# A change to a kernel

A Trainium2 kernel in raw Bass. Each change is traced through the code before it is run; then its result is given, and at the end why.

## The inputs

From the reference program:

~~~python
kernel_name = 'mk_prb_d1_jaxref_r4_513f70'
~~~

The reference program's inputs, by name, type and shape:

~~~text
L0_attn_x: float32 [1, 2048, 512]
L0_attn_slope_rate: float32 [16, 1, 1]
L0_attn_W_qkvu: float32 [2048, 512]
L0_attn_W_out: float32 [512, 512]
L0_ffn_w_router: float32 [512]
L0_ffn_wq: float32 [512, 2048]
L0_ffn_bq: float32 [2048]
L0_ffn_wk: float32 [512, 1024]
L0_ffn_bk: float32 [1024]
L0_ffn_wv: float32 [512, 1024]
L0_ffn_bv: float32 [1024]
L0_ffn_wo: float32 [2048, 512]
L0_ffn_w_gate: float32 [512, 2048]
L0_ffn_w_up: float32 [512, 2048]
L0_ffn_w_down: float32 [2048, 512]
L0_ffn_ln1_w: float32 [512]
L0_ffn_ln2_w: float32 [512]
~~~

## The kernel

This version passes the check below. Parts that the changes do not touch are left out, as marked.

~~~python
import math
import concourse.bass as bass
from concourse import mybir
from contextlib import ExitStack
P = 128
N_TOK, DM = 2048, 512
NH, DH = 16, 32
NK = DM // P
GROUP = 256
G = N_TOK // GROUP
CH = GROUP // P
N_TILES = N_TOK // P
SEL = N_TOK // 8
NS = SEL // P
FH, FKV, FD = 16, 8, 128
NPROJ = 8
PER_SLOT = NPROJ // CH
XT_AHEAD = 4
NX, NXN, NXR, NUO = 4, 4, 3, 3
KB = 1024
def build(nc, x, xT, WT, WoT, s_hid, s_head, w_router, wq, bq, wk, bk, wv, bv, wo, w_gate, w_up,
          w_down, ln1, ln2, rope, scores, ln_all, xn_all, uo_all, out):
    f32, f32r, bf16, i32 = mybir.dt.float32, mybir.dt.float32r, mybir.dt.bfloat16, mybir.dt.int32
    ALU, ACT = mybir.AluOpType, mybir.ActivationFunctionType
    V, S, T, Q = nc.vector, nc.scalar, nc.tensor, nc.gpsimd
    x_t = x.rearrange("(n p) d -> n p d", p=P)
    xT_t = xT.rearrange("(n p) d -> n p d", p=P)
    xn_t = xn_all.rearrange("(n p) d -> n p d", p=P)
    out_t = out.rearrange("(n p) d -> n p d", p=P)
# ... lines 30 to 33 left out
    with ctx:
        start_of_sbuf, end_of_sbuf = nc.sbuf_base + 31 & ~31, nc.sbuf_usable_end
        def at(name, kb, shape, dt=f32):
            offset = start_of_sbuf + int(kb * KB)
            size = math.prod(shape[1:]) * (2 if dt == bf16 else 4)
            assert offset + size <= end_of_sbuf, name
            return nc.alloc_sbuf_tensor_at(name, shape, dt, offset=offset)
        W_SPLIT = {q: tuple(at(f"W{q}{part}", 16 * n + 8 * i, [P, NK, DM], f32r) for i, part in enumerate("hl"))
# ... lines 42 to 46 left out
        KR = at("KR", 64, [P, FKV, SEL])
        x1, delta = (at(n, kb, [P, NS, DM]) for n, kb in (("x1", 64), ("delta", 68)))
        KT, QT, VT, UT = ([at(f"{n}{p}", 80 + 16 * p + 4 * i, [P, CH, DM] if n == "VT" else [P, NK, GROUP]) for p in range(2)]
# ... lines 50 to 53 left out
        QR = [at(f"QR{i}", kb, [P, 4, SEL]) for i, kb in enumerate((112, 158, 96, 104))]
        MTh, MTl = ([at(f"MT{i}{part}", kb, [P, 4, SEL], f32r) for i, kb in enumerate(homes)]
                    for part, homes in (("h", (112, 158, 96, 104)), ("l", (116, 162, 100, 108))))
        VA = [at(f"VA{i}", kb, [P, NS, DM]) for i, kb in enumerate((92, 120))]
        X = [at(f"X{i}", kb, [P, DM]) for i, kb in enumerate((120, 122, 124, 112))]
        XN = [at(f"XN{i}", kb, [P, DM]) for i, kb in enumerate((126, 128, 130, 212))]
        s_bc = at("s_bc", 120, [P, N_TOK])
        one_hot = at("one_hot", 120, [P, N_TILES, SEL], bf16)
        ties = at("ties", 128, [P, N_TOK], bf16)
        XA = at("XA", 132, [P, 2, NK, P])
        MR = at("MR", 154, [P, 2, 2 * P])
        hs = at("hs", 132, [P, NS, DM])
        marks = [at(f"marks{i}", 136 + 4 * i, [P, N_TOK], bf16) for i in range(2)]
        lag, ahead = (at(n, kb, [P, P]) for n, kb in (("lag", 136), ("ahead", 136.5)))
        score_rows = at("score_rows", 136, [N_TILES, P])
        dump = at("dump", 140, [P, DM])
        xsn = at("xsn", 136, [P, NS, DM])
        tab = at("tab", 140, [P, NS * 2 * FD])
        XR = [at(f"XR{i}", kb, [P, DM]) for i, kb in enumerate((140, 142, 190))]
        HTh, HTl = (at(n, kb, [P, NK, SEL], f32r) for n, kb in (("HTh", 144), ("HTl", 148)))
        CS = at("CS", 152, [P, 2, SEL])
        raw_out = at("raw_out", 144, [P, NK, DM])
        uoh, uol = ([at(f"{n}{i}", kb, [P, NK, P], f32r) for i, kb in enumerate(homes)]
                    for n, homes in (("uoh", (154, 132, 186)), ("uol", (156, 134, 188))))
        DEC, A = (at(n, kb, [P, NH, P]) for n, kb in (("DEC", 158), ("A", 166)))
        QD, KD = at("QD", 174, [P, NK, P]), at("KD", 176, [P, DM])
        qdec, sq = (at(n, kb, [P, NK, P]) for n, kb in (("qdec", 178), ("sq", 180)))
        state, state_dec = (at(n, kb, [P, NK, DH]) for n, kb in (("state", 184), ("state_dec", 186)))
        kdec = at("kdec", 182, [P, DM])
        uo = at("uo", 190, [P, 2, NK, P])
        park_l, park_h = (at(n, kb, [P, 2, NK, P], f32r) for n, kb in (("park_l", 190), ("park_h", 116)))
        sq_sum = at("sq_sum", 194.5, [P, P])
        SM, PR, PN = (at(n, kb, [P, 2, 3 * P]) for n, kb in (("SM", 166), ("PR", 169), ("PN", 172)))
        PT = at("PT", 175, [P, 2, 3 * P])
# ... lines 88 to 104 left out
        def col(n):
            taken[0] += n
            assert taken[0] <= 340
            return small[:, taken[0] - n:taken[0]]
        def cols2(n):
            return col(2 * n).rearrange("p (a b) -> p a b", a=2)
        mv, var_eps, gain, shift, ms_all, r_all = col(2 * N_TILES), *(col(N_TILES) for _ in range(5))
# ... lines 112 to 116 left out
        score_all, n_ge, n_gt, n_eq, rank, chosen, place, before = (col(N_TILES) for _ in range(8))
# ... lines 118 to 120 left out
        def wide(w):
            return lambda i: w.rearrange("(k p) n -> p k n", p=P)[:, :, i * DM:(i + 1) * DM]
        def tall(w):
            return lambda i: w.rearrange("(h p) n -> p h n", p=P)[:, 4 * i:4 * i + 4, :]
        source = {"K": wide(wk), "V": wide(wv), "Q": wide(wq), "O": tall(wo), "G": wide(w_gate), "U": wide(w_up),
                  "D": tall(w_down)}
        order = ["K0", "V0", "Q0", "V1", "Q1", "K1", "Q2", "O0", "Q3", "O1", "O2", "O3",
                 "G0", "U0", "G1", "U1", "D0", "G2", "U2", "D1", "G3", "U3", "D2", "D3"]
        block_of = {k: n for n, k in enumerate(order)}
        def halves(b):
            return whi[b % 3], wlo[b % 3]
        units = [("K0", 0), ("V0", 0), ("K0", 1), ("V0", 1), ("Q0", 0), ("V1", 0), ("Q0", 1), ("V1", 1)]
        units += [(k, p) for k in ("Q1", "K1", "Q2", "Q3") for p in range(2)]
        in_chunks = 8
        unit_of_step = {1: 8, 2: 9, 3: 10, 4: 11, 5: 12, 6: 13, 8: 14, 9: 15}
        PT_AT, PV_AT, WO_AT = 2, 3, 4
        STEPS = FH + WO_AT
        late_outs, last_outs = (10, 11, 12), (13, 14, 15)
        out_steps = [0, 2, 4, 5, 7, 10, 11, 12, 13, 14]
        out_at = {h: n for n, h in enumerate(out_steps)}
        bank_jobs = [("unit", u) for u in range(in_chunks)]
        for h in range(STEPS):
            bank_jobs += [("unit", unit_of_step[h])] if h in unit_of_step else []
            bank_jobs += [("out", out_at[h])] if h in out_at else []
        bank_jobs += [("out", N) for N in late_outs]
        def job_bank(kind, n):
            if kind == "out" and n in last_outs:
                return (B[4], B[5], B[0])[n - last_outs[0]]
            return B[2 + bank_jobs.index((kind, n)) % 2]
        def unit_needed(h):
            kv = h // (FH // FKV)
            return max(units.index((f"Q{h // 4}", h % 4 // 2)), units.index((f"K{kv // 4}", kv % 4 // 2))) + 1
        def unit_dst(u):
            k, p = units[u]
            i = int(k[1])
            if k[0] == "V":
                return VA[i][:, p, :]
            return QR[i][:, 2 * p:2 * p + 2, :] if k[0] == "Q" else KR[:, 4 * i + 2 * p:4 * i + 2 * p + 2, :]
        def value_bias(h):
            return bqkv[:, FKV + FH + h // (FH // FKV):FKV + FH + h // (FH // FKV) + 1]
        def kq_count(u):
            return sum(units[n][0][0] != "V" for n in range(u + 1))
        def value_count(u):
            return u + 1 - kq_count(u)
        hi_after = {2: "O0", 4: "Q3", 6: "O1", 8: "O2", 9: "O3", 12: "G0"}
        load_at = {0: "Q3", 1: "O1", 3: "O2", 5: "O3", 7: "G0", 9: "U0", 10: "G1", 13: "U1", 19: "D0"}
        def ln_tiles(N):
            return [M for M in (2 * N + 7, 2 * N + 8) if NXN <= M < N_TILES]
        RANK, CHOOSE, INDEX, HIDDEN = 6, 10, 11, 12
        def ranked(N, position):
            return 4 * (N - RANK) + position if RANK <= N < RANK + N_TILES // 4 else None
        psum = ctx.enter_context(nc.psum_tensor("banks", [P, 8, 512], f32))
        B = [psum[:, n, :] for n in (0, 7, 1, 2, 4, 3, 6, 5)]
# ... lines 174 to 176 left out
        def rms_bank(N):
            return pick_bank if N in (N_TILES - 3, N_TILES - 2) else out_bank
        def sum_of(j):
            return sums[:, j, :]
        def column_of(h):
            return (h % 4 + h // 4) % 4
        def by_row(h):
            return NK * (h % 4) + h // 4
        def xt_bank(M):
            return B[6] if M == 1 else turn_bank
        def proj_bank(tile):
            return B[{2: 0, 3: 1, 4: 4, 5: 7}.get(tile, 2 + tile % 2)]
        def tiles4(ap):
            return ap.rearrange("p (k m) -> p k m", k=4)
        def chunk(tiles, N):
            return tiles[N // CH % 2][:, :, N % CH * P:(N % CH + 1) * P]
        def sems(names):
            return [ctx.enter_context(nc.semaphore(n)) for n in names.split()]
        class Chain:
            def __init__(self, eng, done):
                self.eng, self.done, self.n = eng, done, 0
            def link(self, ins):
                self.n += 1
                ins.then_inc(self.done, 1)
                self.eng.wait_ge(self.done, self.n)
        x_in, xn_out = sems("x_in_0 x_in_1 x_in_2 x_in_3"), sems("xn_out_0 xn_out_1 xn_out_2 xn_out_3")
        ln_out, xt_sub, xt_ok = sems("ln_out_0 ln_out_1 ln_out_2 ln_out_3"), *sems("xt_sub xt_ok")
        xa_in, uo_out = (sems(f"{n}_even {n}_odd") for n in ("xa_in", "uo_out"))
        xr_in, stored, raw_in, ur_in = (sems(f"{n}_0 {n}_1 {n}_2") for n in ("xr_in", "stored", "raw_in", "ur_in"))
        shead_in, shid_in, wr_in, sbc_in, score_out = sems("shead_in shid_in wr_in sbc_in score_out")
        part_in, out_w_in = sems("part_in out_w_in")
        w_raw_k, w_raw_q = sems("w_k_0 w_k_1 w_k_2 w_k_3"), sems("w_q_0 w_q_1 w_q_2 w_q_3")
        w_raw = dict(zip("VU", sems("w_raw_v w_raw_u")))
        picked, scattered, base_out, sums_in = sems("picked scattered base_out sums_in")
        consts, iota_ok, masks_ok, tok_ok, lag_ok = sems("consts iota_ok masks_ok tok_ok lag_ok")
        decays_ok, dec_ok, causal_ok = sems("decays_ok dec_ok causal_ok")
        k_w_hi, k_w_lo, q_w_hi, q_w_lo, v_w_hi, v_w_lo = sems("k_w_hi k_w_lo q_w_hi q_w_lo v_w_hi v_w_lo")
        u_w_hi, u_w_lo, o_w_hi, o_w_lo = sems("u_w_hi u_w_lo o_w_hi o_w_lo")
        var_ok, rstd_ok, xn_ok, score_ok, gains_ok = sems("var_ok rstd_ok xn_ok score_ok gains_ok")
        xt_ps, xt_hi, xt_lo, proj_ps, proj_sb = sems("xt_ps xt_hi xt_lo proj_ps proj_sb")
        q_dec, kt_ps, k_dec = sems("q_dec kt_ps k_dec")
        s_ps, masked, inter_ps, kv_ps, pv_ps = sems("s_ps masked inter_ps kv_ps pv_ps")
        state_dk, state_ok, uo_ok, sq_ok, sum_sq, rms_ps, ms_ok, r_ok = sems(
            "state_dk state_ok uo_ok sq_ok sum_sq rms_ps ms_ok r_ok")
        uo_hi, uo_lo, out_ps, base_ok, final_ok = sems("uo_hi uo_lo out_ps base_ok final_ok")
        turned_ps, turned_ok, compared, tied, counted = sems("turned_ps turned_ok compared tied counted")
        rank_ok, cnt_ps, oh_ok, idx_ps, idx_ok, pick_read = sems("rank_ok cnt_ps oh_ok idx_ps idx_ok pick_read")
        dve_chain, pool_chain, state_zero = sems("dve_chain pool_chain state_zero")
        fw_hi, fw_lo = sems("fw_hi fw_lo")
        var_s_ok, r_s_ok, hs_ok, ht_ps, tab_ps = sems("var_s_ok r_s_ok hs_ok ht_ps tab_ps")
        cs_ok, ht_hi, ht_lo, sel_ok = sems("cs_ok ht_hi ht_lo sel_ok")
        unit_ps, unit_b, rope_ok, value_ok = sems("unit_ps unit_b rope_ok value_ok")
        sc_ps, sm_ok, exp_ok, pn_ok, pt_ps, pt_ok = sems("sc_ps sm_ok exp_ok pn_ok pt_ps pt_ok")
        sum_ok, ot_ps, ot_hi, ot_lo, wo_ps = sems("sum_ok ot_ps ot_hi ot_lo wo_ps")
        gate_exp, gate_ok = sems("gate_exp gate_ok")
        ao_ok, g_ps, u_ps, sg_ok, mt_ok, mt_hi, mt_lo = sems("ao_ok g_ps u_ps sg_ok mt_ok mt_hi mt_lo")
        down_ps, delta_ok = sems("down_ps delta_ok")
        def last_use(b):
            if b < 3:
                return proj_ps, NPROJ * (G - 1) + 2 * (b + 2)
            k, i = order[b - 3][0], int(order[b - 3][1])
            if k in "KVQ":
                return unit_ps, units.index((f"{k}{i}", 1)) + 1
            return {"O": (wo_ps, 4 * i + 4), "G": (g_ps, 2 * i + 2), "U": (u_ps, 2 * i + 2),
                    "D": (down_ps, i + 1)}[k]
        def proj_tiles(N):
            group = N // CH + 1
            return [NPROJ * group + PER_SLOT * (N % CH) + i for i in range(PER_SLOT)] if group < G else []
        def unit_at(N, position):
            return 4 * (N - (N_TILES - CH)) + position if N >= N_TILES - CH else None
# ... lines 247 to 249 left out
        def _(sp):
            def load_x(M):
                if M >= NX:
                    sp.wait_ge(xn_ok, M - NX + 1)
                sp.dma_start(X[M % NX][:], x_t[M]).then_inc(x_in[M % NX], 16)
            def store_xn(M):
                sp.wait_ge(xn_ok, M + 1)
                sp.dma_start(xn_t[M], XN[M % NXN][:]).then_inc(xn_out[M % NXN], 16)
            def store_ln(M):
                sp.wait_ge(rstd_ok, M + 1)
                sp.dma_start(ln_all[M].rearrange("(p t) -> p t", t=2), mv[:, M, :]).then_inc(ln_out[M % NXN], 16)
            def load_turned(M):
                if M >= NXN + 2:
                    sp.wait_ge(xt_lo, M - 1)
                sp.dma_start(XA[:, M % 2].rearrange("p k t -> p (k t)"), xT_t[M]).then_inc(xa_in[M % 2], 16)
                sp.wait_ge(ln_out[M % NXN], 16 * (M // NXN))
                sp.dma_start(MR[:, M % 2, :], ln_all[M].partition_broadcast(P)).then_inc(xa_in[M % 2], 16)
            def store_uo(N):
                sp.wait_ge(uo_lo, N + 1)
                for part, src in enumerate((park_h, park_l)):
                    sp.dma_start(uo_all[N, part], src[:, N % 2].bitcast(f32).rearrange("p k m -> p (k m)"))\
                        .then_inc(uo_out[N % 2], 16)
            def load_uo(N):
                if N == 0:
                    sp.wait_ge(xt_lo, N_TILES)
                elif N == 1:
                    sp.wait_ge(ht_ps, 2), sp.wait_ge(sel_ok, NS)
                elif N == 2:
                    sp.wait_ge(state_ok, N_TILES - 1)
                else:
                    sp.wait_ge(out_ps, N - NUO + 1)
                sp.wait_ge(uo_out[N % 2], 32 * (N // 2 + 1))
                for part, dst in enumerate((uoh, uol)):
                    sp.dma_start(dst[N % NUO][:].bitcast(f32).rearrange("p k m -> p (k m)"), uo_all[N, part])\
                        .then_inc(ur_in[N % NUO], 16)
            def load_x_again(N):
                if N < 2:
                    sp.wait_ge(tab_ps, 1)
                elif N < NXR:
                    for c in range(2):
                        sp.wait_ge(uo_out[c], 32 * N_TILES // 2)
                else:
                    sp.wait_ge(stored[N % NXR], 16 * (N // NXR))
                sp.dma_start(XR[N % NXR][:], x_t[N]).then_inc(xr_in[N % NXR], 16)
            def store(N):
                sp.wait_ge(final_ok, N + 1)
                sp.dma_start(out_t[N], XR[N % NXR][:]).then_inc(stored[N % NXR], 16)
            def store_base(N):
                sp.wait_ge(base_ok, N + 1)
                sp.dma_start(out_t[N], XR[N % NXR][:]).then_inc(base_out, 16)
            def load_sums(N):
                sp.wait_ge(scattered, 16 * NS), sp.wait_ge(base_out, 16 * len(last_outs))
                sp.dma_start(XR[N % NXR][:], out_t[N]).then_inc(sums_in, 16)
            def load_block(b):
                k = order[b]
                if b == 0:
                    sp.wait_ge(idx_ps, 1)
                elif b < 3:
                    sp.wait_ge(proj_ps, NPROJ * (G - 1) + 2)
                else:
                    sp.wait_ge(fw_lo, b - 2)
                sp.dma_start(raw[b % 3][:], source[k[0]](int(k[1]))).then_inc(raw_in[b % 3], 16)
            load_x(0)
            sp.dma_start(shead, s_head.partition_broadcast(P)).then_inc(shead_in, 16)
            load_x(1)
# ... lines 315 to 372 left out
            for h in range(STEPS):
                if h in out_at:
                    n = out_at[h]
                    load_uo(n + NUO)
                    store(n)
                    load_x_again(n + 2)
                    if h == out_steps[-1]:
                        load_x_again(n + 3)
                if h in load_at:
                    load_block(block_of[load_at[h]])
            for b in range(block_of["D0"] + 1, len(order)):
                load_block(b)
                if b == block_of["D0"] + 1:
                    for N in late_outs:
                        store(N)
                    for N in last_outs:
                        load_uo(N)
                        load_x_again(N)
                if b == block_of["D0"] + 3:
                    for N in last_outs:
                        store_base(N)
            for N in last_outs:
                load_sums(N)
            for N in last_outs:
                store(N)
            for c in range(NXR):
                sp.wait_ge(stored[c], 16 * len(range(c, N_TILES, NXR)))
        @block.scalar
        def _(act):
            def first_weights_hi(q, loaded, done, quarters):
                for k in quarters:
                    act.wait_ge(loaded[k], 16)
                    S.activation(W_SPLIT[q][0][:, k, :], raw_w[q][:, k, :], ACT.Copy).then_inc(done, 1)
            def weights_hi(q, high):
                act.wait_ge(w_raw[q], 16)
                for k in range(NK):
                    S.activation(W_SPLIT[q][0][:, k, :], raw_w[q][:, k, :], ACT.Copy).then_inc(high, 1)
            def out_weights_hi():
                act.wait_ge(out_w_in, 16)
                S.activation(Woh[:], raw_out[:], ACT.Copy).then_inc(o_w_hi, 1)
            def xt_high(M):
                if M < NXN:
                    act.wait_ge(xt_ps, M + 1)
                    src = tiles4(xt_bank(M)[:])
                else:
                    act.wait_ge(xt_ok, M - NXN + 1)
                    src = XA[:, M % 2]
                act.wait_ge(proj_ps, NPROJ * max(M // CH - 1, 0))
                S.activation(xTh[:, M // CH % 2, :, M % CH * P:(M % CH + 1) * P], src, ACT.Copy).then_inc(xt_hi, 1)
# ... lines 422 to 440 left out
            def count_marks(n):
                if n is not None:
                    act.wait_ge(compared, n + 1)
                    S.activation(marks[n % 2][:], marks[n % 2][:], ACT.Copy, accum_out=n_ge[:, n:n + 1])\
                        .then_inc(counted, 1)
            def mean_square(N):
                act.wait_ge(rms_ps, N + 1)
                S.activation(ms_all[:, N:N + 1], rms_bank(N)[:, 0:1], ACT.Identity, bias=eps_rms).then_inc(ms_ok, 1)
            def decay_tables(part):
                act.wait_ge(iota_ok, 3), act.wait_ge(lag_ok, 1), act.wait_ge(shead_in, 16)
                if part == 1:
                    act.wait_ge(shid_in, 16)
                    for k in range(NK):
                        S.activation(QD[:, k, :], ahead[:], ACT.Exp, scale=shid[:, k:k + 1])
                    S.activation(bdec, shid, ACT.Exp, scale=-float(P))
                    S.activation(KD[:].rearrange("p (h d) -> p h d", h=NH), shead.unsqueeze(2).to_broadcast([P, NH, DH]),
                                 ACT.Exp, scale=age).then_inc(decays_ok, 1)
                for h in (range(0, 4), range(4, 8), range(8, NH))[part]:
                    ins = S.activation(DEC[:, by_row(h), :], lag[:], ACT.Exp, scale=shead[:, h:h + 1])
                ins.then_inc(decays_ok, 1)
            def block_hi(b):
                act.wait_ge(raw_in[b % 3], 16 * (b // 3 + 1))
                act.wait_ge(*last_use(b))
                S.activation(halves(b)[0][:], raw[b % 3][:], ACT.Copy).then_inc(fw_hi, 1)
            def hidden_high(n):
                act.wait_ge(part_in, 16 * 5)
                for k in range(NK):
                    act.wait_ge(ht_ps, NK // 2 * n + k // 2 + 1)
                    if n and k == 0:
                        act.wait_ge(unit_ps, len(units))
                    ins = S.activation(HTh[:, k, :], B[k // 2][:, (k % 2) * SEL:(k % 2 + 1) * SEL], ACT.Copy,
                                       scale=ln12[:, n, k:k + 1])
                    if k % 2:
                        ins.then_inc(ht_hi, 1)
            def unit_values(u):
                act.wait_ge(unit_ps, u + 1)
                S.activation(unit_dst(u), job_bank("unit", u)[:], ACT.Copy).then_inc(value_ok, 1)
            def uo_high(N):
                act.wait_ge(uo_ok, N + 1)
                if N >= 2:
                    act.wait_ge(uo_out[N % 2], 32 * (N // 2))
                S.activation(park_h[:, N % 2], uo[:, N % 2], ACT.Copy).then_inc(uo_hi, 1)
            def base(N):
                act.wait_ge(xr_in[N % NXR], 16 * (N // NXR + 1)), act.wait_ge(gains_ok, 1)
                S.activation(XR[N % NXR][:], XR[N % NXR][:], ACT.Identity, scale=gain[:, N:N + 1],
                             bias=shift[:, N:N + 1]).then_inc(base_ok, 1)
            def in_position(N, position, tiles):
                u = unit_at(N, position)
                if tiles:
                    evacuate(tiles[position])
                elif u is not None and units[u][0][0] == "V":
                    unit_values(u)
            act.wait_ge(consts, 1)
            S.activation(table_dump[:, 0:1], eps_rms, ACT.Exp)
            decay_tables(0)
            first_weights_hi("K", w_raw_k, k_w_hi, (0, 1))
            xt_high(0)
# ... lines 498 to 504 left out
            for N in slots_of_chunks:
# ... lines 506 to 537 left out
                if N == N_TILES - 1:
                    act.wait_ge(sel_ok, NS)
                    S.activation(gate, sel_score, ACT.Exp, scale=-1.0).then_inc(gate_exp, 1)
                    mean_square(N - 1)
                    block_hi(5)
# ... lines 543 to 549 left out
            def normalised(h):
                act.wait_ge(sum_ok, h + 1)
                if h >= 2:
                    act.wait_ge(pt_ps, h - 1)
                for t, cols in ((0, slice(0, P)), (1, slice(P, 3 * P))):
                    ins = S.activation(PN[:, h % 2, cols], PR[:, h % 2, cols], ACT.Copy, scale=pinv[:, h % 2, t:t + 1])
                ins.then_inc(pn_ok, 1)
            for h in range(STEPS):
# ... lines 558 to 581 left out
                if 0 <= g < FH:
                    act.wait_ge(ot_ps, g + 1)
                    if g >= 2:
                        act.wait_ge(wo_ps, g - 1)
                    S.activation(OTh[:, g % 2, :], B[5][:, 0:SEL], ACT.Identity, bias=value_bias(g)).then_inc(ot_hi, 1)
                if h == FH + 1:
                    block_hi(block_of["U0"])
# ... lines 589 to 618 left out
        def _(dve):
# ... lines 620 to 623 left out
            def ln_stats(M):
                s = M % NX
                dve.wait_ge(x_in[s], 16 * (M // NX + 1))
                ch.link(V.bn_stats(stats[:, s, :], X[s][:]))
                ch.link(V.bn_aggr(mv[:, M, :], stats[:, s, :]))
                V.tensor_scalar(var_eps[:, M:M + 1], mv[:, M, 1:2], 1e-5, None, ALU.add).then_inc(var_ok, 1)
            def ln_norm(M):
                s = M % NX
                dve.wait_ge(rstd_ok, M + 1)
                if M >= NXN:
                    dve.wait_ge(xn_out[M % NXN], 16 * (M // NXN)), dve.wait_ge(score_ok, M - NXN + 1)
                    dve.wait_ge(xt_ps, min(M - NXN + 1, NXN))
                V.tensor_scalar(XN[M % NXN][:], X[s][:], mv[:, M, 0:1], rstd[:, M:M + 1], ALU.subtract,
                                ALU.mult).then_inc(xn_ok, 1)
            def router(M):
                dve.wait_ge(wr_in, 16), dve.wait_ge(xn_ok, M + 1)
                if M:
                    dve.wait_ge(score_ok, M)
                V.tensor_tensor_reduce(out=dump[:], in0=XN[M % NXN][:], in1=wr_b[:], scale=1.0, scalar=0.0, op0=ALU.mult,
                                       op1=ALU.add, accum_out=score_all[:, M:M + 1]).then_inc(score_ok, 1)
            def gains():
                ch.link(V.tensor_tensor(shift, mv[:, :, 0], rstd, ALU.mult))
                V.tensor_scalar(gain, rstd, 1.0, None, ALU.add)
                V.tensor_scalar(shift, shift, -1.0, None, ALU.mult).then_inc(gains_ok, 1)
            def xt_low(M):
                at = slice(M % CH * P, (M % CH + 1) * P)
                dve.wait_ge(xt_hi, M + 1)
                src = tiles4(xt_bank(M)[:]) if M < NXN else XA[:, M % 2]
                V.tensor_tensor(xTl[:, M // CH % 2, :, at], src, xTh[:, M // CH % 2, :, at].bitcast(f32),
                                ALU.subtract).then_inc(xt_lo, 1)
            def turned_norm(M):
                dve.wait_ge(xa_in[M % 2], 32 * ((M - NXN) // 2 + 1))
                both = MR[:, M % 2, :].rearrange("p (m t) -> p m t", t=2)
                V.tensor_tensor(XA[:, M % 2], XA[:, M % 2], both[:, :, 0].unsqueeze(1).to_broadcast([P, NK, P]),
                                ALU.subtract).then_inc(xt_sub, 1)
                dve.wait_ge(xt_sub, M - NXN + 1)
                V.tensor_tensor(XA[:, M % 2], XA[:, M % 2], both[:, :, 1].unsqueeze(1).to_broadcast([P, NK, P]),
                                ALU.mult).then_inc(xt_ok, 1)
            def scores_turned():
                dve.wait_ge(turned_ps, 1)
                V.tensor_copy(score_rows[:], pick_bank[0:N_TILES, 0:P]).then_inc(turned_ok, 1)
            def first_weights_lo(q, high, done, quarters=range(NK)):
                for k in quarters:
                    dve.wait_ge(high, k + 1)
                    V.tensor_tensor(W_SPLIT[q][1][:, k, :], raw_w[q][:, k, :], W_SPLIT[q][0][:, k, :].bitcast(f32),
                                    ALU.subtract).then_inc(done, 1)
# ... lines 670 to 683 left out
            def choose_tokens():
                dve.wait_ge(counted, N_TILES), dve.wait_ge(tied, N_TILES)
                ch.link(V.tensor_tensor(rank, n_ge, n_eq, ALU.add))
                V.tensor_scalar(chosen, rank, float(SEL), None, ALU.is_lt)
                V.tensor_scalar(chosen_b[:], rank, float(SEL), None, ALU.is_lt).then_inc(rank_ok, 1)
            def place_tokens():
                dve.wait_ge(cnt_ps, 1), dve.wait_ge(rank_ok, 1)
                ch.link(V.tensor_copy(n_gt, pick_bank[:, N_TILES:2 * N_TILES]))
                ch.link(V.tensor_tensor_scan(before, n_gt, n_ge, 0.0, ALU.add, ALU.bypass))
                ch.link(V.tensor_tensor(before, before, n_gt, ALU.subtract))
                V.tensor_tensor(place, pick_bank[:, 0:N_TILES], before, ALU.add).then_inc(pick_read, 1)
                ch.link(V.tensor_scalar(n_eq, chosen, -float(N_TOK), float(N_TOK), ALU.mult, ALU.add))
                dve.wait_ge(pick_read, 1)
                ch.link(V.tensor_tensor(place, place, n_eq, ALU.add))
                for n in range(N_TILES):
                    ins = V.tensor_scalar(one_hot[:, n, :], slots[:], place[:, n:n + 1], None, ALU.is_equal)
                ins.then_inc(oh_ok, 1)
            def token_indices():
                dve.wait_ge(idx_ps, 1)
                V.tensor_copy(idx_f, pick_bank[:, 0:2 * NS]).then_inc(pick_read, 1)
                dve.wait_ge(pick_read, 2)
                for t in range(NS):
                    ins = V.scalar_tensor_tensor(out=idx[:, t:t + 1], in0=idx_f[:, 2 * t + 1:2 * t + 2],
                                                 scalar=float(P), in1=idx_f[:, 2 * t:2 * t + 1], op0=ALU.mult,
                                                 op1=ALU.add)
                ins.then_inc(idx_ok, 1)
            def mask(N):
                dve.wait_ge(s_ps, N + 1), dve.wait_ge(pv_ps, N), dve.wait_ge(dec_ok, 1)
                for r in range(4):
                    heads = slice(NK * r, NK * r + NK)
                    V.tensor_tensor(A[:, heads, :], tiles4(score_banks[r][:]), DEC[:, heads, :], ALU.mult)\
                        .then_inc(masked, 1)
            def key_decayed(N):
                dve.wait_ge(kt_ps, N + 1), dve.wait_ge(kv_ps, N)
                V.tensor_tensor(kdec[:], turn_bank[:], KD[:], ALU.mult).then_inc(k_dec, 1)
            def new_state(N):
                dve.wait_ge(kv_ps, N + 1), dve.wait_ge(state_dk, N + 1)
                V.tensor_tensor(state[:], turn_bank[:, 0:P].rearrange("p (k e) -> p k e", k=NK), state_dec[:], ALU.add)\
                    .then_inc(state_ok, 1)
            def gated(N):
                dve.wait_ge(pv_ps, N + 1)
                if N >= 2:
                    dve.wait_ge(uo_out[N % 2], 32 * (N // 2))
                V.tensor_tensor(uo[:, N % 2], sums, chunk(UT, N), ALU.mult).then_inc(uo_ok, 1)
            def squares_summed(N):
                dve.wait_ge(sq_ok, N + 1), dve.wait_ge(rms_ps, N)
                V.tensor_reduce(out=sq_sum[:], in_=sq[:].rearrange("p k m -> p m k"), axis=mybir.AxisListType.X,
                                op=ALU.add).then_inc(sum_sq, 1)
            def normed(n, src):
                for t in range(NS):
                    ins = V.tensor_tensor_reduce(out=hs_of[n][:, t, :], in0=src[:, t, :], in1=src[:, t, :], scale=1.0,
                                                 scalar=0.0, op0=ALU.mult, op1=ALU.add, accum_out=sumsq[:, t:t + 1])
                ch.link(ins)
                V.tensor_scalar(ms_s, sumsq, 1.0 / DM, 1e-6, ALU.mult, ALU.add).then_inc(var_s_ok, 1)
                dve.wait_ge(r_s_ok, n + 1)
                for t in range(NS):
                    ins = V.tensor_scalar(hs_of[n][:, t, :], src[:, t, :], r_s[:, t:t + 1], None, ALU.mult)
                ins.then_inc(hs_ok, 1)
            def hidden_low(n):
                for k in range(NK):
                    dve.wait_ge(ht_hi, NK // 2 * n + k // 2 + 1)
                    V.scalar_tensor_tensor(out=HTl[:, k, :], in0=B[k // 2][:, (k % 2) * SEL:(k % 2 + 1) * SEL],
                                           scalar=ln12[:, n, k:k + 1], in1=HTh[:, k, :].bitcast(f32), op0=ALU.mult,
                                           op1=ALU.subtract).then_inc(ht_lo, 1)
            def rotations():
                dve.wait_ge(tab_ps, 1)
                V.tensor_copy(CS[:].rearrange("p a m -> p (a m)"), tab_bank[:]).then_inc(cs_ok, 1)
            def selected_scores():
                dve.wait_ge(ht_ps, 2)
                for t in range(NS):
                    ins = V.tensor_tensor_reduce(out=hs[:, t, :], in0=xsn[:, t, :], in1=wr_b[:], scale=1.0, scalar=0.0,
                                                 op0=ALU.mult, op1=ALU.add, accum_out=sel_score[:, t:t + 1])
                    ins.then_inc(sel_ok, 1)
                    dve.wait_ge(sel_ok, t + 1)
            def low_of(dst, src, high, done):
                V.tensor_tensor(dst, src, high.bitcast(f32), ALU.subtract).then_inc(done, 1)
            def stage(u):
# ... lines 761 to 765 left out
                if n:
                    dve.wait_ge(rope_ok, n)
                half = P // 2
                for i in range(2):
# ... lines 770 to 778 left out
                if u >= in_chunks:
                    dve.wait_ge(unit_b, n + 1)
                    V.tensor_tensor(unit_dst(u), rope1[:], rope2[:], ALU.add).then_inc(rope_ok, 1)
            def in_position(N, position):
                compare(ranked(N, position))
                u = unit_at(N, position)
                if u is not None:
                    stage(u)
            def uo_low(N):
                dve.wait_ge(uo_hi, N + 1)
                low_of(park_l[:, N % 2], uo[:, N % 2], park_h[:, N % 2], uo_lo)
            def final(N):
                dve.wait_ge(out_ps, N + 1), dve.wait_ge(base_ok, N + 1)
                if N in last_outs:
                    dve.wait_ge(sums_in, 16 * len(last_outs))
                dve.wait_ge(r_ok, 1 + N // (N_TILES // 2))
                V.scalar_tensor_tensor(out=XR[N % NXR][:], in0=job_bank("out", N)[:], scalar=r_all[:, N:N + 1],
                                       in1=XR[N % NXR][:], op0=ALU.mult, op1=ALU.add).then_inc(final_ok, 1)
            hs_of = (hs, delta)
            dve.wait_ge(iota_ok, 1)
            V.tensor_scalar(lag[:], lag[:], 0.0, None, ALU.min).then_inc(lag_ok, 1)
            for M in range(CH):
                ln_stats(M)
            for M in range(CH):
                ln_norm(M)
            first_weights_lo("K", k_w_hi, k_w_lo, (0,))
            for M in range(CH):
                xt_low(M)
            first_weights_lo("K", k_w_hi, k_w_lo, (1, 2, 3))
            first_weights_lo("Q", q_w_hi, q_w_lo)
# ... lines 809 to 939 left out
            for t in range(NS):
                dve.wait_ge(down_ps, 4 + t)
                V.scalar_tensor_tensor(out=delta[:, t, :], in0=B[6 + t][:], scalar=gate[:, t:t + 1], in1=ao[:, t, :],
                                       op0=ALU.mult, op1=ALU.add).then_inc(delta_ok, 1)
            for N in last_outs:
                final(N)
        @block.gpsimd
        def _(pool):
# ... lines 948 to 969 left out
            def ln_rstd(tiles):
                pool.wait_ge(var_ok, tiles[-1] + 1), pool.wait_ge(consts, 1)
                s = slice(tiles[0], tiles[-1] + 1)
                Q.tensor_tensor(rstd[:, s], var_eps[:, s], minus_half[:, s], ALU.pow).then_inc(rstd_ok, len(tiles))
            def out_rms(part):
                pool.wait_ge(ms_ok, (part + 1) * N_TILES // 2)
                some = slice(part * N_TILES // 2, (part + 1) * N_TILES // 2)
                Q.tensor_tensor(r_all[:, some], ms_all[:, some], minus_half[:, some], ALU.pow).then_inc(r_ok, 1)
            def rows_rms(n):
                pool.wait_ge(var_s_ok, n + 1), pool.wait_ge(hs_ok, n)
                Q.tensor_tensor(r_s, ms_s, minus_half[:, 0:NS], ALU.pow).then_inc(r_s_ok, 1)
            def out_weights_lo():
                pool.wait_ge(o_w_hi, 1)
                for k in range(NK):
                    ins = Q.tensor_tensor(Wol[:, k, :], raw_out[:, k, :], Woh[:, k, :].bitcast(f32), ALU.subtract)
                ins.then_inc(o_w_lo, 1)
            def q_decayed(N):
                pool.wait_ge(inter_ps, N), pool.wait_ge(decays_ok, 3), pool.wait_ge(proj_sb, NPROJ * (N // CH) + 4)
                Q.tensor_tensor(qdec[:], chunk(QT, N), QD[:], ALU.mult).then_inc(q_dec, 1)
            def state_decayed(N):
                pool.wait_ge(state_ok, N), pool.wait_ge(state_zero, 1), pool.wait_ge(decays_ok, 3)
                Q.tensor_tensor(state_dec[:], state[:], bdec.unsqueeze(2).to_broadcast([P, NK, DH]), ALU.mult)\
                    .then_inc(state_dk, 1)
            def gather():
                pool.wait_ge(idx_ok, 1)
                for t in range(NS):
                    for dst, src in ((xsn[:, t, :], xn_all), (tab[:, t * 2 * FD:(t + 1) * 2 * FD], rope)):
                        Q.indirect_dma_start(out=dst, out_offset=None, in_=src,
                                             in_offset=bass.IndirectOffsetOnAxis(ap=idx[:, t:t + 1], axis=0))\
                            .then_inc(picked, 16)
            def rotated(u):
                pool.wait_ge(unit_b, kq_count(u))
                Q.tensor_tensor(unit_dst(u), rope1[:], rope2[:], ALU.add).then_inc(rope_ok, 1)
            def block_lo(b):
                pool.wait_ge(fw_hi, b + 1)
                high, low = halves(b)
                for k in range(4):
                    ins = Q.tensor_tensor(low[:, k, :], raw[b % 3][:, k, :], high[:, k, :].bitcast(f32), ALU.subtract)
                ins.then_inc(fw_lo, 1)
# ... lines 1009 to 1064 left out
            for t in range(NS):
                pool.wait_ge(delta_ok, t + 1)
                if t == 0:
                    for c in range(NXR):
                        pool.wait_ge(stored[c], 16 * len(range(c, last_outs[0], NXR)))
                    pool.wait_ge(base_out, 16 * len(last_outs))
                Q.indirect_dma_start(out=out, out_offset=bass.IndirectOffsetOnAxis(ap=idx[:, t:t + 1], axis=0),
                                     in_=delta[:, t, :], in_offset=None, compute_op=ALU.add).then_inc(scattered, 16)
            pool.wait_ge(scattered, 16 * NS)
        @block.tensor
        def _(pe):
            def split_matmuls(dst, lhs, rhs, first, last):
                (lh, ll), (rh, rl) = lhs, rhs
                T.matmul(dst, lh, rh, start=first, stop=False)
                T.matmul(dst, lh, rl, start=False, stop=False)
                return T.matmul(dst, ll, rh, start=False, stop=last)
            def transposed(M):
                pe.wait_ge(masks_ok, 1), pe.wait_ge(xn_ok, M + 1)
                if M >= 2:
                    pe.wait_ge(xt_lo, M)
                for k in range(NK):
                    ins = T.transpose(xt_bank(M)[:, k * P:(k + 1) * P], XN[M][:, k * P:(k + 1) * P], ident[:])
                ins.then_inc(xt_ps, 1)
# ... lines 1088 to 1146 left out
            def rms(N):
                pe.wait_ge(sum_sq, N + 1), pe.wait_ge(consts, 1)
                if N in (N_TILES - 3, N_TILES - 2):
                    pe.wait_ge(masked, 4 * N + 8)
                T.matmul(rms_bank(N)[:, 0:1], sq_sum[:], mean1, start=True, stop=True).then_inc(rms_ps, 1)
            def project_out(N):
                pe.wait_ge(o_w_hi, 1), pe.wait_ge(o_w_lo, 1), pe.wait_ge(ur_in[N % NUO], 32 * (N // NUO + 1))
                if N not in last_outs:
                    bank_free(("out", N))
                for k in range(NK):
                    ins = split_matmuls(job_bank("out", N)[:], (uoh[N % NUO][:, k, :], uol[N % NUO][:, k, :]), (Woh[:, k, :], Wol[:, k, :]),
                                        k == 0, k == NK - 1)
                ins.then_inc(out_ps, 1)
            def keys_turned(N):
                pe.wait_ge(xt_lo, NXN), pe.wait_ge(state_ok, N)
                for k in range(NK):
                    ins = T.transpose(turn_bank[:, k * P:(k + 1) * P], chunk(KT, N)[:, k, :], ident[:])
                ins.then_inc(kt_ps, 1)
# ... lines 1165 to 1180 left out
            def new_keys_values(N):
                pe.wait_ge(k_dec, N + 1)
                for h in range(NH):
                    j, r = h // 4, h % 4
                    cols = slice(DH * h, DH * h + DH)
                    ins = T.matmul(turn_bank[DH * r:DH * r + DH, j * DH:(j + 1) * DH], kdec[:, cols],
                                   VT[N // CH % 2][:, N % CH, cols], start=True, stop=True)
                ins.then_inc(kv_ps, 1)
            def scores_turned():
                pe.wait_ge(score_ok, N_TILES), pe.wait_ge(masked, 4 * RANK)
                T.transpose(pick_bank[0:N_TILES, 0:P], score_all, ident[:]).then_inc(turned_ps, 1)
            def count_chosen():
                pe.wait_ge(rank_ok, 1), pe.wait_ge(tok_ok, 1), pe.wait_ge(masked, 4 * CHOOSE + 4)
                T.matmul(pick_bank[:, 0:N_TILES], above[:], chosen_b[:], start=True, stop=True)
                T.matmul(pick_bank[:, N_TILES:2 * N_TILES], ones_sq[:], chosen_b[:], start=True, stop=True)\
                    .then_inc(cnt_ps, 1)
            def index_chosen():
                pe.wait_ge(oh_ok, 1), pe.wait_ge(masked, 4 * INDEX + 4)
                for t in range(NS):
                    for n in range(N_TILES):
                        ins = T.matmul(pick_bank[:, 2 * t:2 * t + 2], one_hot[:, n, t * P:(t + 1) * P], tok2[:, n, :],
                                       start=n == 0, stop=n == N_TILES - 1)
                ins.then_inc(idx_ps, 1)
            def rotations_turned():
                pe.wait_ge(picked, 16 * 2 * NS), pe.wait_ge(masked, 4 * HIDDEN + 8)
                for half in range(2):
                    for t in range(NS):
                        at = half * SEL + t * P
                        ins = T.transpose(tab_bank[:, at:at + P],
                                          tab[:, t * 2 * FD + half * P:t * 2 * FD + (half + 1) * P], ident[:])
                ins.then_inc(tab_ps, 1)
            def hidden_transposed(n):
                pe.wait_ge(hs_ok, n + 1)
                for k in range(NK):
                    for t in range(NS):
                        at = (k % 2) * SEL + t * P
                        ins = T.transpose(B[k // 2][:, at:at + P], (hs, delta)[n][:, t, k * P:(k + 1) * P], ident[:])
                    if k % 2:
                        ins.then_inc(ht_ps, 1)
            def block_ready(b):
                pe.wait_ge(fw_hi, b + 1), pe.wait_ge(fw_lo, b + 1)
            def bank_free(job):
                n = bank_jobs.index(job) - 2
                if n < 0:
                    pe.wait_ge(proj_sb, NPROJ * G + n + 1)
                elif bank_jobs[n][0] == "out":
                    pe.wait_ge(final_ok, bank_jobs[n][1] + 1)
                else:
                    u = bank_jobs[n][1]
                    if units[u][0][0] == "V":
                        pe.wait_ge(value_ok, value_count(u))
                    else:
                        pe.wait_ge(unit_b, kq_count(u))
            def pair(bank, b, p):
                high, low = halves(b)
                for i in range(2):
                    cols = slice((2 * p + i) * P, (2 * p + i + 1) * P)
                    for k in range(NK):
                        ins = split_matmuls(bank[:, i * SEL:(i + 1) * SEL], (high[:, k, cols], low[:, k, cols]),
                                            (HTh[:, k, :], HTl[:, k, :]), k == 0, k == NK - 1)
                return ins
# ... lines 1242 to 1256 left out
            def in_position(N, position):
                tiles, u = proj_tiles(N), unit_at(N, position)
                if tiles:
                    project(tiles[position])
                elif u is not None:
                    if u == 0:
                        pe.wait_ge(ht_hi, NK // 2), pe.wait_ge(ht_lo, NK)
                    unit(u)
            def awake(times):
                pe.wait_ge(masks_ok, 1)
                for n in range(times):
                    T.matmul(B[0][:, 0:P], ident[:], ident[:], start=True, stop=True)
# ... lines 1269 to 1308 left out
            for h in range(STEPS):
                if h == 0:
                    pe.wait_ge(ms_ok, N_TILES - 1)
                if h < FH:
                    kv = h // (FH // FKV)
                    pe.wait_ge(rope_ok, kq_count(unit_needed(h) - 1)), pe.wait_ge(masked, 4 * N_TILES)
                    if h == 1:
                        pe.wait_ge(uo_ok, N_TILES), pe.wait_ge(sq_ok, N_TILES)
# ... lines 1317 to 1335 left out
                if 0 <= g < FH:
                    kv = g // (FH // FKV)
                    cols = slice(kv % 4 * FD, (kv % 4 + 1) * FD)
                    pe.wait_ge(value_ok, value_count(units.index((f"V{kv // 4}", 1))))
                    pe.wait_ge(pt_ok, g + 1), pe.wait_ge(ot_lo, g)
                    T.matmul(B[5][:, 0:SEL], VA[kv // 4][:, 0, cols], PT[:, g % 2, 0:SEL], start=True, stop=False)
# ... lines 1342 to 1360 left out
            def gate_up(j):
                for k, done, first in (("G", g_ps, 0), ("U", u_ps, 2)):
                    b = block_of[f"{k}{j}"]
                    block_ready(b)
                    for p in range(2):
                        m = 2 * j + p
                        if m >= 2:
                            pe.wait_ge(sg_ok if k == "G" else mt_ok, m - 1)
                        elif k == "U":
                            pe.wait_ge(final_ok, last_outs[0])
                        ins = pair(B[first + m % 2], b, p)
                        ins.then_inc(done, 1)
# ... lines 1373 to 1394 left out
_NAMES = ("w_router", "wq", "bq", "wk", "bk", "wv", "bv", "wo", "w_gate", "w_up", "w_down")
def kernel(**inputs):
# ... lines 1397 to 1399 left out
    W = {k: np.asarray(v) for k, v in inputs.items()}
# ... lines 1401 to 1421 left out
    args = {n[3:]: nc.dram_tensor(n, a.shape, mybir.dt.from_np(a.dtype), kind="ExternalInput").ap()
            for n, a in data.items()}
    scores = nc.dram_tensor("scores", [N_TOK], mybir.dt.float32).ap()
    ln_all = nc.dram_tensor("ln_all", [N_TILES, 2 * P], mybir.dt.float32).ap()
    xn_all = nc.dram_tensor("xn_all", [N_TOK, DM], mybir.dt.float32).ap()
    uo_all = nc.dram_tensor("uo_all", [N_TILES, 2, P, DM], mybir.dt.float32).ap()
    out = nc.dram_tensor("out", [N_TOK, DM], mybir.dt.float32, kind="ExternalOutput").ap()
# ... lines 1429 to 1432 left out
~~~

## The check

Each version is built for the chip and then run in the instruction-level simulator with its race detector on. The run must end, and the outputs must be finite and agree with the reference within bounds. A version can fail by a data race, a semaphore race, a deadlock, NaN or inf, wrong values, a read of memory that it has not written, or a refusal by the build. The simulator fills memory that was never written with NaN and refuses most reads of bytes that still belong to an earlier tile.

## Change 1, to the kernel above

~~~diff
--- before.py
+++ after.py
@@ -69,7 +69,7 @@
         dump = at("dump", 140, [P, DM])
         xsn = at("xsn", 136, [P, NS, DM])
         tab = at("tab", 140, [P, NS * 2 * FD])
-        XR = [at(f"XR{i}", kb, [P, DM]) for i, kb in enumerate((140, 142, 190))]
+        XR = [at(f"XR{i}", kb, [P, DM]) for i, kb in enumerate((140, 142, 190, 152))]
         HTh, HTl = (at(n, kb, [P, NK, SEL], f32r) for n, kb in (("HTh", 144), ("HTl", 148)))
         CS = at("CS", 152, [P, 2, SEL])
         raw_out = at("raw_out", 144, [P, NK, DM])
@@ -135,8 +135,8 @@
         unit_of_step = {1: 8, 2: 9, 3: 10, 4: 11, 5: 12, 6: 13, 8: 14, 9: 15}
         PT_AT, PV_AT, WO_AT = 2, 3, 4
         STEPS = FH + WO_AT
-        late_outs, last_outs = (10, 11, 12), (13, 14, 15)
-        out_steps = [0, 2, 4, 5, 7, 10, 11, 12, 13, 14]
+        late_outs, last_outs = (9, 10, 11), (12, 13, 14, 15)
+        out_steps = [0, 2, 4, 7, 10, 11, 12, 13, 14]
         out_at = {h: n for n, h in enumerate(out_steps)}
         bank_jobs = [("unit", u) for u in range(in_chunks)]
         for h in range(STEPS):
@@ -145,7 +145,7 @@
         bank_jobs += [("out", N) for N in late_outs]
         def job_bank(kind, n):
             if kind == "out" and n in last_outs:
-                return (B[4], B[5], B[0])[n - last_outs[0]]
+                return (B[4], B[5], B[0], B[1])[n - last_outs[0]]
             return B[2 + bank_jobs.index((kind, n)) % 2]
         def unit_needed(h):
             kv = h // (FH // FKV)
@@ -231,6 +231,8 @@
         gate_exp, gate_ok = sems("gate_exp gate_ok")
         ao_ok, g_ps, u_ps, sg_ok, mt_ok, mt_hi, mt_lo = sems("ao_ok g_ps u_ps sg_ok mt_ok mt_hi mt_lo")
         down_ps, delta_ok = sems("down_ps delta_ok")
+        def rows_of(N):
+            return XR[N % NXR] if N < N_TILES - 1 else XR[NXR]
         def last_use(b):
             if b < 3:
                 return proj_ps, NPROJ * (G - 1) + 2 * (b + 2)
@@ -288,18 +290,20 @@
                 elif N < NXR:
                     for c in range(2):
                         sp.wait_ge(uo_out[c], 32 * N_TILES // 2)
+                elif N == N_TILES - 1:
+                    sp.wait_ge(rope_ok, kq_count(len(units) - 1))
                 else:
                     sp.wait_ge(stored[N % NXR], 16 * (N // NXR))
-                sp.dma_start(XR[N % NXR][:], x_t[N]).then_inc(xr_in[N % NXR], 16)
+                sp.dma_start(rows_of(N)[:], x_t[N]).then_inc(xr_in[N % NXR], 16)
             def store(N):
                 sp.wait_ge(final_ok, N + 1)
-                sp.dma_start(out_t[N], XR[N % NXR][:]).then_inc(stored[N % NXR], 16)
+                sp.dma_start(out_t[N], rows_of(N)[:]).then_inc(stored[N % NXR], 16)
             def store_base(N):
                 sp.wait_ge(base_ok, N + 1)
-                sp.dma_start(out_t[N], XR[N % NXR][:]).then_inc(base_out, 16)
+                sp.dma_start(out_t[N], rows_of(N)[:]).then_inc(base_out, 16)
             def load_sums(N):
                 sp.wait_ge(scattered, 16 * NS), sp.wait_ge(base_out, 16 * len(last_outs))
-                sp.dma_start(XR[N % NXR][:], out_t[N]).then_inc(sums_in, 16)
+                sp.dma_start(rows_of(N)[:], out_t[N]).then_inc(sums_in, 16)
             def load_block(b):
                 k = order[b]
                 if b == 0:
@@ -386,11 +390,13 @@
                     for N in late_outs:
                         store(N)
                     for N in last_outs:
-                        load_uo(N)
+                        if N < N_TILES - 1:
+                            load_uo(N)
                         load_x_again(N)
                 if b == block_of["D0"] + 3:
                     for N in last_outs:
                         store_base(N)
+            load_uo(N_TILES - 1)
             for N in last_outs:
                 load_sums(N)
             for N in last_outs:
@@ -482,7 +488,7 @@
                 S.activation(park_h[:, N % 2], uo[:, N % 2], ACT.Copy).then_inc(uo_hi, 1)
             def base(N):
                 act.wait_ge(xr_in[N % NXR], 16 * (N // NXR + 1)), act.wait_ge(gains_ok, 1)
-                S.activation(XR[N % NXR][:], XR[N % NXR][:], ACT.Identity, scale=gain[:, N:N + 1],
+                S.activation(rows_of(N)[:], rows_of(N)[:], ACT.Identity, scale=gain[:, N:N + 1],
                              bias=shift[:, N:N + 1]).then_inc(base_ok, 1)
             def in_position(N, position, tiles):
                 u = unit_at(N, position)
@@ -792,8 +798,8 @@
                 if N in last_outs:
                     dve.wait_ge(sums_in, 16 * len(last_outs))
                 dve.wait_ge(r_ok, 1 + N // (N_TILES // 2))
-                V.scalar_tensor_tensor(out=XR[N % NXR][:], in0=job_bank("out", N)[:], scalar=r_all[:, N:N + 1],
-                                       in1=XR[N % NXR][:], op0=ALU.mult, op1=ALU.add).then_inc(final_ok, 1)
+                V.scalar_tensor_tensor(out=rows_of(N)[:], in0=job_bank("out", N)[:], scalar=r_all[:, N:N + 1],
+                                       in1=rows_of(N)[:], op0=ALU.mult, op1=ALU.add).then_inc(final_ok, 1)
             hs_of = (hs, delta)
             dve.wait_ge(iota_ok, 1)
             V.tensor_scalar(lag[:], lag[:], 0.0, None, ALU.min).then_inc(lag_ok, 1)
~~~

### Trace

1. The hunks, in the diff's order.
 - `XR` gains `XR[3]` at 152 KiB, `[P, DM]` fp32, 2 KiB. `NXR` stays 3.
 - `late_outs` becomes (9, 10, 11), `last_outs` (12, 13, 14, 15). `out_steps` drops step 5 and keeps nine entries.
 - `job_bank` maps outs 12 to 15 to B[4], B[5], B[0], B[1].
 - `rows_of(N)` gives `XR[N % 3]` below 15 and `XR[3]` for 15.
 - `load_x_again(15)` waits on `rope_ok` instead of `stored[0]`. Loads and stores go through `rows_of`, while the semaphores keep `N % NXR`.
 - `load_uo(15)` moves behind every `load_block`.
 - `base` and `final` use `rows_of`.

2. Space of `XR[3]`. DM * 4 = 2048 bytes, so it covers 152 to 154 KiB. `CS` at 152 is 2 * 256 * 4 = 2048 bytes, the same range. `HTl` at 148 holds 4 * 256 * 4 = 4096 bytes and ends at 152. `raw_out` at 144 holds 8 KiB and ends at 152. `uoh[0]` and `MR` start at 154. Among the printed buffers only `CS` shares the range; some allocations are left out.

3. Can the load into `XR[3]` overtake a rotation that reads `CS`? The new wait is `rope_ok >= kq_count(15)`. The 16 units contain four V ones, so the value is 12. Each K or Q unit adds one through `ALU.add).then_inc(rope_ok, 1)`, on Pool for early units and on VectorE for late ones. The add consumes `rope1` and `rope2`, and is gated by `unit_b`. `stage` is partly left out, so the exact reads of `CS` are unseen; as printed, all 12 sums follow their rotations. The count 12 is reachable and equals all of them. `CS` is dead by then, as far as the printed lines show.

4. Bank jobs. The list is 8 units, then out0 (h=0), u8, u9, out1, u10, u11, out2, u12, u13, out3 (h=7), u14, u15, out4 to out8 (h=10 to 14), and out9 to out11. That is 28 entries; out8 is index 24, out9 to out11 are 25 to 27. They alternate B[3], B[2], B[3], and `bank_free` looks two jobs back in the same list. `gate_up` for U waits on `final_ok >= last_outs[0]` = 12, which covers outs 0 to 11, the only ones on B[2] and B[3]. This holds.

5. B[1] for out 15. `gate_up` puts G at `B[0 + m % 2]`, so m = 7 is the last user of B[1] and m = 6 of B[0]. The wait ahead of the last projections sits in the left-out PE part; whether it covers m = 7 is not visible. No finding rests on it.

6. SP order for the tail. At `b == D0 + 1`: stores of 9, 10, 11; then `load_uo(12)` (waits `out_ps >= 10`), `load_x_again(12)` (waits `stored[0] >= 16 * 4` = 64: outs 0, 3, 6, 9). Then 13 (`out_ps >= 11`, `stored[1] >= 64`), 14 (`out_ps >= 12`, `stored[2] >= 64`), and then `load_x_again(15)` with only `rope_ok >= 12`.
 None of these needs out 12 projected, so SP does not block itself here. `load_uo(15)` waits `out_ps >= 13` and reuses slot 0 of out 12; it comes after block 23, whose load needs `fw_lo >= 21`. Block 20's high half needs the use of block 17, which is G2. No printed cycle arises.

7. Data slots: rows 12, 13, 14 go to XR[0], XR[1], XR[2], and row 15 to XR[3]. XR[0] is free after store 9. The bytes do not collide.

8. Semaphores of those slots. `load_x_again` still ends in `.then_inc(xr_in[N % NXR], 16)`. For N = 12 and N = 15 this is `xr_in[0]` both times. After loads 0, 3, 6, 9 it stands at 64. Load 12 brings it to 80, load 15 to 96. `base(12)` waits `xr_in[0] >= 16 * (12 // 3 + 1)` = 80; `base(15)` waits for 96.
 Question: can load 15 be in flight before ScalarE has passed the wait for 80? In the old code load 15 waited `stored[0] >= 80`, so store 12, hence `final(12)`, `base_ok >= 13` and the wait for 80, came first. The new code drops that chain.

9. Does another wait replace it? Between the issue of load 12 and load 15 SP waits on:
 - `out_ps >= 11` and `>= 12`: outs up to 11, nothing of row 12.
 - `uo_out`: stores of `uo`, older.
 - `stored[1] >= 64`, `stored[2] >= 64`: rows 10 and 11. `final(11)` needs `base_ok >= 12`, which is `base(0)` to `base(11)`, not `base(12)`.
 - `rope_ok >= 12`: attention rotations.
 None implies that load 12 has landed or that ScalarE has taken its wait. Both loads can be outstanding on one semaphore.

10. Does the common SP queue order them? "DMA: Bandwidth & Descriptors" in the Trainium skill says that completion is not FIFO per issuing engine, that each of the engines a DMA uses posts its own +1, and that with two DMAs in flight on one semaphore the wait for the earlier can pass before that DMA has fully landed. Each load covers 128 partitions, so 16 engines post. The value 80 can be met by, say, 12 increments of load 12 and 4 of load 15. `base(12)` would then read and rewrite XR[0] while part of row 12 is still arriving. The wait for 80 can be met by different increments: this closes as a fault.

11. Remaining shared semaphores. `stored[0]` receives stores 12 and 15 together, but the only later wait is the final total `16 * 6` = 96. The Pool wait uses `len(range(c, 12, 3))` = 4, so 64 each, all from outs below 12; stores 12 to 15 come later, behind `sums_in`. `base_out` and `sums_in` are awaited at the full 64. `ur_in[0]` for 15 follows `out_ps >= 13`, after `project_out(12)` took its wait. These all count correctly.

12. Row 15's accesses themselves: `base(15)` waits for the full 96, so XR[3] is written before it is read. `store_base` follows `base_ok >= 16`, and `load_sums` follows `base_out` 64 before rewriting the rows. Operands stay fp32 in SBUF with the same shapes.

13. Weighing: the aliasing of `CS` and the bank map give no printed failure; the placement of the last projections is unseen and stays a minor risk. The fault that stands on printed lines is `xr_in[0]`, shared by loads 12 and 15 with nothing between them that orders the wait for 80. The resulting early read of XR[0] is a consequence of the same unordered increments, so the forecast is a semaphore race on `xr_in_0`, reported before any wrong value.

Verdict before the run: it fails with a semaphore race (chance of passing: 9 in 100).

### Result

The version failed with a semaphore race.

~~~text
SemaphoreRace: Activation (I-1415) waits for semaphore $118 xr_in_0 >= 80, which can be met by SP (I-521) (incremented it to 80) and also by SP (I-535) (incremented it to 96): on hardware the wait may pass after either.
~~~

## Trying a fix

Step 8 found this fault and step 9 the missing order: Activation I-1415 is the wait for 80 in `base(12)`, SP I-521 is load 12, and SP I-535 is load 15, which reaches 96. The repair tried here orders load 15 after that wait; `store_base(12)` already waits `base_ok >= 13`, so load 15 can go behind it.

~~~diff
--- before.py
+++ after.py
@@ -393,8 +393,10 @@
                         if N < N_TILES - 1:
                             load_uo(N)
-                        load_x_again(N)
+                            load_x_again(N)
                 if b == block_of["D0"] + 3:
                     for N in last_outs:
                         store_base(N)
+                        if N == last_outs[0]:
+                            load_x_again(N_TILES - 1)
             load_uo(N_TILES - 1)
             for N in last_outs:
~~~

SP now issues load 15 only after `base_ok >= 13`, which `base(12)` raises after its wait for 80. Counts and space stay unchanged. `base(15)` needs load 15, which needs only `base(12)` and `rope_ok >= 12`, so no printed cycle arises before block 20. The unseen guard on B[1] for out 15, or an unseen buffer at 152 KiB, may be a second fault that the first one hid. Chance of passing: 70 in 100.

The patched version passed the check.

The run confirms that row 15's load, issued behind `store_base(12)`, ends the race; the patched version was not run on a chip. It is a cure: row 15 keeps `XR[3]`. Given up is its overlap with load 12 and with the waits for blocks 18 and 19. The forecast's "needs only `base(12)` and `rope_ok >= 12`" is false: SP order also puts load 15 behind those blocks, which wait for `fw_lo` at 16 and 17. The calls of `base(12)` to `base(15)` on ScalarE, and most of its `block_hi` calls, are left out, so only the run shows that the new order does not deadlock.

## Why change 1 failed

An increment that a wait did not count is safe when it is ordered after that wait, or after the increments that the wait counted; load 15's had neither order. The old wait on `stored[0]` supplied the first. The DMA page cited in step 10 also reports stale reads on trn2, so a chip could be harmed too: `base(12)` could rewrite `XR[0]` before row 12 had fully landed (this kernel on a chip: not run).

The trace in hindsight. The forecast before the run was right. Steps 8, 9 and 10 decided it and hold. Step 3 rested partly on the left-out lines of `stage`, and step 5 on left-out PE lines. The patched version keeps `XR[3]` over `CS`, the wait on `rope_ok` and the bank map, and passes, so those doubts gave no fault in the simulator; that settles nothing about the chip. The split of 12 and 4 increments in step 10 is an example, not run.

To carry over. When a row gets its own buffer and its reload drops the wait on the old slot, check whether its DMA semaphore is still picked by the old slot index: the dropped wait may also have kept two loads from being in flight on one semaphore.
